# A change to a kernel

A Trainium2 kernel in raw Bass. Each change is traced through the code before it is run; then its result is given, and at the end why.

## The inputs

From the reference program:

~~~python
kernel_name = 'mk_gps_d1_gnn_r8_5834b6'
~~~

The reference program's inputs, by name, type and shape:

~~~text
x: float32 [6250, 256]
src: int32 [106250]
dst: int32 [106250]
L0_gnn_ln_w: float32 [256]
L0_gnn_ln_b: float32 [256]
L0_gnn_W1: float32 [256, 512]
L0_gnn_att_src1: float32 [8, 64]
L0_gnn_att_dst1: float32 [8, 64]
L0_gnn_b1: float32 [512]
L0_gnn_W2: float32 [512, 256]
L0_gnn_att_src2: float32 [1, 256]
L0_gnn_att_dst2: float32 [1, 256]
L0_gnn_b2: float32 [256]
L0_mix_t: float32 [4]
L0_mix_w_qkv: float32 [256, 384]
L0_mix_mem_kv: float32 [2, 4, 32, 4]
L0_mix_w_out: float32 [128, 256]
L0_mix_b_out: float32 [256]
L0_mix_g_out: float32 [256]
L0_mix_g_pre: float32 [256]
L0_ffn_gate_w: float32 [256, 8]
L0_ffn_gate_b: float32 [8]
L0_ffn_w1: float32 [8, 256, 1024]
L0_ffn_b1: float32 [8, 1024]
L0_ffn_w2: float32 [8, 1024, 256]
L0_ffn_b2: float32 [8, 256]
~~~

## The kernel

This version passes the check below. Parts that the changes do not touch are left out, as marked.

~~~python
from contextlib import ExitStack
import math
import concourse.bass as bass
from concourse import mybir
F32 = mybir.dt.float32
I32 = mybir.dt.int32
BF16 = mybir.dt.bfloat16
ALU = mybir.AluOpType
ACT = mybir.ActivationFunctionType
X = mybir.AxisListType.X
RMAX = bass.bass_isa.ReduceOp.max
IndexOn = bass.IndirectOffsetOnAxis
P = 128
N, D = 6250, 256
TILES = -(-N // P)
NP = TILES * P
LAST = N - (TILES - 1) * P
E = 106250
GROUP = 2 * P
GROUPS = -(-E // GROUP)
STEPS = GROUPS + TILES - 1
SLOTS = 2 * STEPS
# ... lines 23 to 25 left out
HALF = 4 * C1 + 4
# ... lines 27 to 29 left out
EPS = 1e-5
# ... lines 31 to 35 left out
EXPERTS, FF = 8, 1024
CAP = -(-5 * N // (4 * EXPERTS))
CT = -(-CAP // P)
ROWX = 2 * D + 4
AT_W, AT_ID = 2 * D, 2 * D + 1
NOBODY = float(1 << 20)
def tiles(eng, first, last, unroll):
    whole = (last - first) // unroll
# ... lines 44 to 47 left out
    else:
        whole = 0
    for s in range(first + whole * unroll, last):
        yield s, s % unroll
def turns(eng, first, last, ring):
    whole = (last - first) // ring
# ... lines 54 to 61 left out
class Chain:
    def __init__(self, eng, sem):
        self.eng, self.sem, self.base, self.n = eng, sem, 0, 0
    def at(self, base):
        self.base, self.n = base, 0
    def link(self, ins):
        self.n += 1
        ins.then_inc(self.sem, 1)
        self.eng.wait_ge(self.sem, self.base + self.n)
    def closed(self, per_step):
        assert self.n == per_step, self.n
def carver(arena):
    taken = [0]
    def place(name, shape):
        n = math.prod(shape[1:])
        part = arena[:, taken[0]:taken[0] + n]
        taken[0] += n
        names = "abcd"[:len(shape) - 1]
        return part.rearrange(f"p ({' '.join(names)}) -> p {' '.join(names)}", **dict(zip(names[1:], shape[2:]))) if len(shape) > 2 else part
    return place
def one(ap, axis, n):
    shape = list(ap.shape)
    shape.insert(axis, n)
    return ap.unsqueeze(axis).to_broadcast(shape)
def gps_program(nc, x, src, dst, ln_w, ln_b, W1, att_s1, att_d1, b1, W2, att_s2, att_d2, b2,
# ... lines 87 to 89 left out
    with root:
# ... lines 91 to 93 left out
        table2 = dram("table2", [NP, ROW2])
        xbuf = dram("xbuf", [EXPERTS * CT * P, ROWX])
# ... lines 96 to 101 left out
        def allocator(stack):
            def sb(name, shape, dt=F32):
                return stack.enter_context(nc.sbuf_tensor(name, shape, dt))
            def sem(name):
                taken.append(nc.alloc_semaphore(name=name))
                return taken[-1]
            return sb, sem
        sb, sem = allocator(root)
        PS = root.enter_context(nc.psum_tensor("PS", [P, 8, 512], F32))
        ident = sb("ident", [P, P])
        iota_row = sb("iota_row", [P, P])
        ones = sb("ones", [P, P])
        mean = sb("mean", [P, TILES])
        rstd = sb("rstd", [P, TILES])
        SRC = sb("SRC", [P, SLOTS], I32)
        DST = sb("DST", [P, SLOTS])
        TK = sb("TK", [1, KT * P], I32)
        AD2 = sb("AD2", [P, TILES, 2])
        unit = sb("unit", [P, TILES])
        dev = locals()
        with ExitStack() as mid:
            sb1, _ = allocator(mid)
# ... lines 124 to 128 left out
            front(nc, allocator, dev)
            ADM = sb1("ADM1", [P, TILES, 2 * H1])
            SELF = sb1("SELF1", [P, TILES, H1])
            ACC = sb1("ACC1", [P, TILES, ROW1])
            walk(nc, allocator, dev, LAYER1, table1, AD1, ADM, SELF, ACC)
            between(nc, allocator, dev, ACC, SELF, AD2)
        recycle()
        weights = sb("weights", [P, 8 * FF + 2 * D + 2 * FF // P])
        carve = carver(weights[:, :])
        w1, w2 = carve("w1", [P, 2, 2, FF]), carve("w2", [P, 2, FF // P, D])
        c2, c1 = carve("c2", [P, 2, D]), carve("c1", [P, 2, FF // P])
        dev.update(c1=c1, c2=c2, w1=w1, w2=w2)
# ... lines 141 to 160 stand in the diff
def front(nc, allocator, dev):
    PS, ident, iota_row, ones, mean, rstd, unit, SRC, DST, TK, AD1 = (dev[k] for k in (
        "PS", "ident", "iota_row", "ones", "mean", "rstd", "unit", "SRC", "DST", "TK", "AD1"))
    W2A, b1c, b1m, table1, x, W1, src, dst = (dev[k] for k in ("W2A", "b1c", "b1m", "table1", "x", "W1", "src", "dst"))
    FROM = [sum(PIECES[:p]) for p in range(len(PIECES) + 1)]
    half = HALF + 8
    whole = TILES - 1
    with ExitStack() as st:
        sb, sem = allocator(st)
        xt = sb("xt", [P, TILES, D])
        Y = sb("Y", [P, 4, D])
        YT = sb("YT", [P, 4, 2, P])
        row = sb("row", [P, 4, ROW1])
# ... lines 174 to 179 left out
        bn = sb("bn", [P, TILES, 6])
        va, ta, nmr = (sb(n, [P, TILES]) for n in ("va", "ta", "nmr"))
        tu, tv = sb("tu", [P, TILES]), sb("tv", [P, TILES])
        att2 = sb("att2", [P, 2, D])
        last_i = sb("last_i", [1, GROUPS], I32)
# ... lines 185 to 193 left out
        blanked, zeroed, consts = sem("x_blanked"), sem("zeroed"), sem("consts")
        own, fold_own, edge_own = sem("norm_own"), sem("fold_own"), sem("edge_own")
        to_root, rooted, scaled = sem("to_root"), sem("rooted"), sem("scaled")
# ... lines 197 to 203 left out
        block = st.enter_context(nc.Block())
        @block.sync
        def _(sp):
# ... lines 207 to 215 left out
            sp.dma_start(xt[0:LAST, whole, :], x[whole * P:N, :]).then_inc(x_in[-1], 16)
            sp.dma_start(W2A[:, :, 1:1 + D], dev["W2"].rearrange("(k p) n -> p k n", p=P)).then_inc(w2_in, 16)
            for j, v in enumerate(("att_s2", "att_d2")):
                sp.dma_start(att2[:, j, :], dev[v].rearrange("a c -> (a c)").partition_broadcast(P)).then_inc(w2_in, 16)
            with nc.allow_non_contiguous_dma(reason="a bias per partition"):
                sp.dma_start(b1c[:, :], dev["b1"].rearrange("(k p) -> p k", p=P)).then_inc(w2_in, 16)
            for t in range(TILES):
                sp.wait_ge(rows_ready, t + 1)
                sp.dma_start(table1[t * P:(t + 1) * P, :], row[:, t % 4, :]).then_inc(rows_stored[t % 4], 16)
# ... lines 225 to 227 left out
        def _(pool):
            pool.memset(xt[:, whole, :], 0.0).then_inc(blanked, 1)
            pool.memset(ident[:, :], 0.0).then_inc(zeroed, 1)
            pool.memset(ones[:, :], 1.0).then_inc(consts, 1)
            pool.wait_ge(zeroed, 1)
            pool.affine_select(out=ident[:, :], in_=ident[:, :], compare_op=ALU.not_equal, fill=1.0,
                               base=0, pattern=[[-1, P]], channel_multiplier=1).then_inc(consts, 1)
            pool.iota(iota_row[:, :], [[1, P]], base=0, channel_multiplier=0,
                      allow_small_or_imprecise_dtypes=True).then_inc(consts, 1)
            pool.iota(grp[:, :], [[1, GROUPS]], base=0, channel_multiplier=0,
                      allow_small_or_imprecise_dtypes=True).then_inc(consts, 1)
            pool.iota(step_f[:, :], [[P, KT]], base=0, channel_multiplier=1,
                      allow_small_or_imprecise_dtypes=True).then_inc(consts, 1)
# ... lines 241 to 263 left out
            def copy(t):
                act.wait_ge(y_turned, t + 1)
                if t > 3:
                    act.wait_ge(tile_done, t - 3)
                act.activation(YT[:, t % 4, :, :], PS[:, 4 + t % 2, 0:2 * P].rearrange("p (k q) -> p k q", k=2), ACT.Copy).then_inc(y_copied, 1)
# ... lines 269 to 282 left out
            def turn(t):
                pe.wait_ge(y_ready, t + 1)
                if t > 1:
                    pe.wait_ge(y_copied, t - 1)
                for k in range(2):
                    last = pe.transpose(PS[:, 4 + t % 2, k * P:(k + 1) * P], Y[:, t % 4, k * P:(k + 1) * P], ident[:, :])
                last.then_inc(y_turned, 1)
# ... lines 290 to 333 left out
            def statistics(p, some):
                a, b = FROM[p], FROM[p + 1]
                if some[0] == a:
                    dve.wait_ge(x_in[p], 32 if b == TILES else 16)
                for t in some:
                    last = dve.bn_stats(bn[:, t, :], xt[:, t, :])
                if some[-1] == b - 1:
                    own_.link(last)
# ... lines 342 to 487 left out
        self.row = row
# ... lines 489 to 493 left out
def walk(nc, allocator, dev, layer, table, AD, ADM, SELF, ACC, arena=None):
    PS, ident, iota_row, ones, SRC, DST, TK = (dev[k] for k in (
        "PS", "ident", "iota_row", "ones", "SRC", "DST", "TK"))
    H, W = layer.heads, layer.wide
# ... lines 498 to 502 left out
    with ExitStack() as st:
        sb, sem = allocator(st)
        place = sb if arena is None else carver(arena)
        G = place(tag + "G", [P, RING, B, layer.row])
        idx = sb(tag + "idx", [P, RING, B], I32)
        S = place(tag + "S", [P, RING, B, P])
# ... lines 509 to 517 left out
        hot = sem(tag + "hot")
# ... lines 519 to 522 left out
        summed = sem(tag + "summed")
        merged = sem(tag + "merged")
        own = sem(tag + "logit_own")
# ... lines 526 to 555 left out
        block = st.enter_context(nc.Block())
        @block.sync
        def _(sp):
            if H == 1:
                sp.wait_ge(blank_ready, 2)
                for e in range(EXPERTS):
                    rows = dev["xbuf"][e * CT * P:(e + 1) * CT * P, :].rearrange("(p j) n -> p j n", p=P)
                    sp.dma_start(rows, one(blank[:, :], 1, CT)).then_inc(cleared, 16)
                sp.wait_ge(cleared, 16 * EXPERTS)
# ... lines 565 to 592 left out
        def _(act):
# ... lines 594 to 600 left out
            def weigh(n, r):
                act.wait_ge(z_ready, n + 1)
                if H == 8:
                    out = G[:, r, :, :].rearrange("p b (a c) -> p b a c", a=2)[:, :, :, 4 * C1:]
                    act.activation(out, Z[:, r % 2, :, :].rearrange("p b (a c) -> p b a c", a=2), ACT.Exp).then_inc(weighed, 1)
                else:
                    act.activation(PW[:, r, :, :], Z[:, r % 2, :, :], ACT.Exp).then_inc(weighed, 1)
            def scale_last(n, r):
                if H == 8:
                    act.wait_ge(weighed, n + 1)
                    for h in range(H):
                        at, w = h // 4 * HALF + h % 4 * C1, h // 4 * HALF + 4 * C1 + h % 4
# ... lines 613 to 617 left out
            for at in range(HALFWAY, TILES, 4):
                some = range(at, min(at + 4, TILES))
                act.activation(ACC[:, some[0]:some[-1] + 1, :], nothing(some), ACT.Copy, scale=0.0).then_inc(zeroed, 1)
            act.wait_ge(flag_ready, 1)
            with act.If(act.value_load(wide[0:1, 0:1], min_val=0, max_val=1) > 0):
                act.activation(xidx[:, :], SRC[:, 0:1], ACT.Copy).then_inc(xstaged, 1)
                for s, _ in tiles(act, 1, SLOTS, 1):
                    act.wait_ge(xfetched, 16 * s)
                    act.activation(xidx[:, :], SRC[:, bass.ds(s, 1)], ACT.Copy).then_inc(xstaged, 1)
# ... lines 627 to 648 left out
        def _(pe):
            def turn(n, r):
                pe.wait_ge(hot, n + 1)
                if not isinstance(n, int) or n > 1:
                    pe.wait_ge(st_ready, n - 1)
                out = PS[:, 4 + r % 2, :].bitcast(BF16)
                for b in range(B):
                    upper = S[:, r, b, :].bitcast(BF16).rearrange("p (q two) -> p q two", two=2)[:, :, 1]
                    last = pe.transpose(out[:, b * P:(b + 1) * P], upper, ident16[:, :])
                last.then_inc(turned, 1)
            def spread_nodes(n, r, t=None):
# ... lines 660 to 663 left out
                for j in range(2):
                    for b in (2 * j, 2 * j + 1):
                        for i in range(3):
                            last = pe.matmul(PS[:, 6 + r % 2, b * 2 * H:(b + 1) * 2 * H], ST[:, r % 2, b, :],
                                             parts[:, i, bass.ds(t[j], 1), :].rearrange("p a b -> p (a b)"), start=i == 0, stop=i == 2)
                last.then_inc(spread, 1)
            def sum_up(n, r, j):
# ... lines 671 to 675 left out
                    pe.wait_ge(merged, k)
                for b in (2 * j, 2 * j + 1):
                    for a in range(layer.banks):
                        if H == 8:
                            lhsT, rhs = S[:, r, b, :], G[:, r, b, a * HALF:(a + 1) * HALF]
                        else:
                            lhsT, rhs = SW[:, r % 2, b, :], G[:, r, b, 1:1 + W]
                        last = pe.matmul(PS[:, 2 * j + a, 0:W // layer.banks], lhsT, rhs, start=b % 2 == 0, stop=b % 2 == 1)
                last.then_inc(summed, 1)
            def step(n, r):
# ... lines 686 to 693 stand in the diff
            pe.matmul(PS[:, 7, 0:2 * H], extc[:, 0:1].to_broadcast([2 * H, P]), ident[0:2 * H, 0:2 * H], start=True, stop=True).then_inc(ext_all, 1)
            pe.wait_ge(flag_ready, 1)
            with pe.If(pe.value_load(wide[0:1, 0:1], min_val=0, max_val=1) > 0):
                for s, _ in tiles(pe, 0, SLOTS, 1):
                    pe.wait_ge(cols, s + 1)
                    for h in range(H):
                        o = PS[:, h // 4, (h % 4) * P:(h % 4 + 1) * P]
                        pe.matmul(o, ones[:, :], diag[:, h, :], start=True, stop=False)
                        last = pe.matmul(o, off[:, :], ident[:, :], start=False, stop=True)
                    last.then_inc(spread_out, 1)
            pe.wait_ge(ident_ready, 1)
            turn(0, 0)
            turn(1, 1)
            pe.wait_ge(parts_ready, 1)
            spread_nodes(0, 0)
            turn(2, 2)
# ... lines 710 to 714 left out
            for n in range(NB - 3, NB):
                for j in range(2):
                    sum_up(n, n % RING, j)
        @block.vector
        def _(dve):
            def one_hot(n, r, slots=range(B)):
                for b in slots:
                    last = dve.tensor_scalar(S[:, r, b, :], iota_row[:, :], DST[:, bass.ds(n * B + b, 1)], None, ALU.is_equal)
                if B - 1 in slots:
                    last.then_inc(hot, 1)
            def logits(n, r, q, between=lambda b: None):
# ... lines 726 to 735 left out
                dve.tensor_tensor(z4, a_src, a_dst, ALU.add).then_inc(own, 1)
                between(0)
                dve.wait_ge(own, 3 * n + 1)
                dve.scalar_tensor_tensor(z, z, SLOPE, z, ALU.mult, ALU.max).then_inc(own, 1)
                between(1)
                dve.wait_ge(own, 3 * n + 2)
                dve.tensor_tensor(z, z, node[:, :, H:2 * H], ALU.subtract).then_inc(own, 1)
                between(2)
                dve.wait_ge(own, 3 * n + 3)
                dve.tensor_scalar(z, z, 1.0, None, ALU.min).then_inc(z_ready, 1)
                between(3)
            def scale(n, r, j):
                dve.wait_ge(weighed, n + 1)
                for b in (2 * j, 2 * j + 1)[:1 if H == 8 and j == 1 else 2]:
                    if H == 8:
                        row = G[:, r, b, :].rearrange("p (a c) -> p a c", a=2)
# ... lines 752 to 757 left out
            def merge(k, j):
                t = tile_of(dve, k)
                dve.wait_ge(summed, k + 1)
# ... lines 761 to 851 left out
        self.loop, self.step, self.base = loop, step, base
# ... lines 853 to 869 left out
    whole = (last - first) // unroll
# ... lines 871 to 880 left out
    at = first
# ... lines 882 to 889 left out
        at = body + depth
    for n in places(eng, at, last, 6):
        yield n, None, None, 0
def walk2(nc, allocator, dev, table, AD, ADM, SELF, ACC, XR, rings):
    PS, ident, iota_row, ones, SRC, DST, TK = (dev[k] for k in (
        "PS", "ident", "iota_row", "ones", "SRC", "DST", "TK"))
    mean, rstd, unit, x, xbuf = (dev[k] for k in ("mean", "rstd", "unit", "x", "xbuf"))
# ... lines 897 to 903 left out
    with ExitStack() as st:
        sb, sem = allocator(st)
        place = carver(rings)
        G = place("w1_G", [P, RING, B, ROW2])
        SW = place("w1_SW", [P, 2, B, P])
        S = place("w1_S", [P, HOT, B, P // 2]).bitcast(BF16)
# ... lines 910 to 917 left out
        staged, hot, turned, st_ready, spread, z_ready, weighed, scaled, summed, merged, own, ident_ready, split, parts_ready, released = (
            sem("w1_" + n) for n in ("staged", "hot", "turned", "st_ready", "spread", "z_ready", "weighed", "scaled", "summed", "merged",
                                     "logit_own", "ident16_ready", "split", "parts_ready", "released"))
# ... lines 921 to 955 left out
        r1, nmr, nmu, ss = (sb(n, [P, TILES]) for n in ("mix_r1", "mix_nmr", "mix_nmu", "mix_ss"))
# ... lines 957 to 968 left out
        block = st.enter_context(nc.Block())
# ... lines 970 to 1036 left out
            def weigh(n, r):
                act.wait_ge(z_ready, n + 1)
                act.activation(PW[:, r, :, :], Z[:, r % 2, :, :], ACT.Exp).then_inc(weighed, 1)
# ... lines 1040 to 1049 left out
                def copy(t):
                    if t.among(TILES):
                        act.wait_ge(a_turned, t.n + 1)
                        if not t.fixed or t.base > 1:
                            act.wait_ge(a_kv, t.n - 1)
                        act.activation(YTA[:, t.slot(2), :, :], PS[:, 1, 0:2 * P].rearrange("p (k q) -> p k q", k=2), ACT.Copy).then_inc(a_yt, 1)
# ... lines 1056 to 1075 left out
                def copy(g):
                    if g.among(PAIRS):
                        rows, j = (LAST + MEM, 1) if g.fixed and g.base == PAIRS - 1 else (P, 2)
                        act.wait_ge(b_turned, g.n + 1)
                        if not g.fixed or g.base > 1:
                            act.wait_ge(b_used, g.n - 1)
                        act.activation(EK[0:rows, g.slot(2), 0:j, :], PS[0:rows, 1, 0:j * P].rearrange("p (j c) -> p j c", j=j), ACT.Copy).then_inc(b_ek, 1)
# ... lines 1083 to 1094 left out
                def copy(t):
                    if t.among(TILES):
                        act.wait_ge(c_turned, t.n + 1)
                        if not t.fixed or t.base > 0:
                            act.wait_ge(c_q, t.n)
                        act.activation(YT[:, :, :], PS[:, 1, 0:2 * P].rearrange("p (k q) -> p k q", k=2), ACT.Copy).then_inc(c_yt, 1)
# ... lines 1101 to 1171 left out
            def turn(n, r, h):
                pe.wait_ge(hot, n + 1)
                if not isinstance(n, int) or n > 1:
                    pe.wait_ge(st_ready, n - 1)
                out = PS[:, 4 + r % 2, :].bitcast(BF16)
                for b in range(B):
                    last = pe.transpose(out[:, b * P:(b + 1) * P], S[:, h, b, :], ident16[:, :])
                last.then_inc(turned, 1)
# ... lines 1180 to 1190 left out
            def sum_up(n, r, j):
                k = 2 * n + j
                pe.wait_ge(scaled, k + 1)
                if not isinstance(n, int) or k > 1:
                    pe.wait_ge(merged, k)
                for b in (2 * j, 2 * j + 1):
                    last = pe.matmul(PS[:, 2 * j, 0:W], SW[:, r % 2, b, :], G[:, r, b, 1:1 + W], start=b % 2 == 0, stop=b % 2 == 1)
                last.then_inc(summed, 1)
# ... lines 1199 to 1534 left out
def between(nc, allocator, dev, ACC, SELF, AD2):
    PS, ident, table1, table2 = (dev[k] for k in ("PS", "ident", "table1", "table2"))
# ... lines 1537 to 1541 left out
    with ExitStack() as st:
        sb, sem = allocator(st)
        RD = sb("RD", [P, TILES, H1])
        HR = sb("HR", [P, 4, ROW1])
# ... lines 1546 to 1548 left out
        row = sb("row2", [P, 4, ROW2])
        own, units = sem("f_own"), sem("f_units")
        mine_in = [sem(f"mine_in{u}") for u in range(4)]
        mine_scaled, mine_added, summed, q_ready = sem("mine_scaled"), sem("mine_added"), sem("f_summed"), sem("f_q_ready")
# ... lines 1553 to 1555 left out
        block = st.enter_context(nc.Block())
# ... lines 1557 to 1607 left out
            def quotient(t):
                if on_vector(t):
                    dve.wait_ge(summed, t // 4 + 1)
                else:
                    dve.wait_ge(mine_added, t - t // 4 + 1)
                o4 = by_head(HP[:, t % RING, :])
                dve.tensor_tensor(o4, o4, one(RD[:, t, :].rearrange("p (a h) -> p a h", a=2), 3, C1), ALU.mult).then_inc(q_ready, 1)
# ... lines 1615 to 1650 left out
        def _(act):
            def exps(g, k):
# ... lines 1653 to 1656 left out
                act.activation(EX[:, i % 4, 0:n], PS[:, i % BANKS, 0:n], ACT.Exp, bias=b1c[:, k:k + 1]).then_inc(ex_ready, 1)
# ... lines 1658 to 1663 left out
            def store(t):
                act.wait_ge(rows_ready, t + 1)
                act.dma_start(table2[t * P:(t + 1) * P, :], row[:, t % 4, :]).then_inc(stored[t % 4], 16)
# ... lines 1667 to 1669 left out
            for g in range(GR):
                mine = members(g)
# ... lines 1672 to 1680 left out
        def _(pe):
            def turn(g, k):
                i, who = FT * g + k, members(g)
                pe.wait_ge(q_ready, who[-1] + 1)
                if i >= BANKS:
                    pe.wait_ge(r_ready, i - BANKS + 1)
                for j, t in enumerate(who):
                    last = pe.transpose(PS[:, i % BANKS, j * P:(j + 1) * P], HP[:, t % RING, k * P:(k + 1) * P], ident[:, :])
                last.then_inc(turned, 1)
            def product(t):
                g, j = t // 4, t % 4
                pe.wait_ge(el_ready, FT * g + FT)
                if t > 1:
                    pe.wait_ge(rows_ready, t - 1)
                for k in range(FT):
                    last = pe.matmul(PS[:, BANKS + t % 2, 0:ROW2], ELT[:, g % 2, k, j * P:(j + 1) * P], W2A[:, k, :],
                                     start=k == 0, stop=k == FT - 1)
                last.then_inc(rows_done, 1)
            for k in range(FT):
                turn(0, k)
            for g in range(GR):
                mine = members(g)
                if g + 1 < GR:
                    turn(g + 1, 0)
                    turn(g + 1, 1)
                for j, t in enumerate(mine):
# ... lines 1707 to 1721 stand in the diff
            def fetch(t, u):
# ... lines 1723 to 1825 stand in the diff
                pe.wait_ge(xn_ready, t + 1)
                if t > 1:
                    pe.wait_ge(xnt_ready, t - 1)
# ... lines 1829 to 1936 stand in the diff
    KF = FF // P
    CH = [(0, 512), (512, CAP - 512)]
    REST = CAP - (CT - 1) * P
    with ExitStack() as st:
        sb, sem = allocator(st)
        XB = sb("XB", [P, 2, CT, ROWX])
        XT = sb("XT", [P, 2, CT * P])
        HT = sb("HT", [P, KF, CAP])
        who = sb("who", [P, 2, CT], I32)
        Y = sb("Ye", [P, 4, D])
        CL = sb("CL", [P, 2, D])
        YX = sb("YX", [P, 2, D])
        number = sb("numb", [P, 2, D], I32)
        finite = sb("fini", [P, 2, D], I32)
# ... lines 1951 to 1954 left out
        turned, copied, up, relu, down, own, o_ready = (sem("e_" + n) for n in ("turned", "copied", "up", "relu", "down", "own", "o_ready"))
        y_ready, who_ready = sem("e_y_ready"), sem("e_who_ready")
        block = st.enter_context(nc.Block())
# ... lines 1958 to 1961 left out
        def _(sp):
            def load_rows(e, u):
                sp.dma_start(XB[:, u, :, :], xbuf[bass.ds(e * CAP, CT * P), :].rearrange("(j p) n -> p j n", p=P)).then_inc(rows_in[u], 16)
# ... lines 1965 to 1972 left out
        def _(pe):
            def turn(e, u):
# ... lines 1975 to 1984 left out
            def widen(e, u):
                pe.wait_ge(copied, 4 * e + 4)
                pe.wait_ge(weights_in[u], (e - u) * 32 + 64)
# ... lines 1988 to 2018 left out
        def _(act):
            for e, u in tiles(act, 0, EXPERTS, 2):
                act.wait_ge(weights_in[u], (e - u) * 32 + 64)
                for c, (at, n) in enumerate(CH):
                    for f in range(KF):
                        act.wait_ge(up, 2 * KF * e + KF * c + f + 1)
                        act.activation(HT[:, f, at:at + n], PS[:, 2 + f % 2, 0:n], ACT.Relu, bias=c1[:, u, f:f + 1]).then_inc(relu, 1)
        @block.gpsimd
        def _(pool):
            for e, u in tiles(pool, 0, EXPERTS, 2):
                pool.wait_ge(who_ready, 2 * e + 2)
                for j in range(CT):
                    pool.wait_ge(o_ready, CT * e + j + 1)
                    pool.sem_inc(released, 1)
                    pool.indirect_dma_start(out, IndexOn(ap=who[:, u, j:j + 1], axis=0), O[:, j % 4, :], None,
                                            bounds_check=N - 1, oob_is_err=False).then_inc(scattered[j % 4], 16)
# ... lines 2035 to 2039 left out
            def copy(e):
                for i in range(4):
                    dve.wait_ge(turned, 4 * e + i + 1)
                    dve.tensor_copy(XT[:, :, 2 * i * P:2 * (i + 1) * P].rearrange("p k (j q) -> p j k q", j=2),
                                    PS[:, i % 2, :].rearrange("p (j k q) -> p j k q", j=2, k=2)).then_inc(copied, 1)
# ... lines 2045 to 2113 left out
~~~

## The check

Each version is built for the chip and then run in the instruction-level simulator with its race detector on. The run must end, and the outputs must be finite and agree with the reference within bounds. A version can fail by a data race, a semaphore race, a deadlock, NaN or inf, wrong values, a read of memory that it has not written, or a refusal by the build. The simulator fills memory that was never written with NaN and refuses most reads of bytes that still belong to an earlier tile.

## Change 1, to the kernel above

~~~diff
--- before.py
+++ after.py
@@ -141,20 +141,14 @@
         with ExitStack() as tokens:
             sbt, _ = allocator(tokens)
             XR = sbt("XR", [P, TILES, ROWX])
-            bn1 = DST[:, 0:6 * TILES].rearrange("p (t a) -> p t a", a=6)
             with ExitStack() as mid:
                 sb2, _ = allocator(mid)
                 ADM = sb2("ADM2", [P, TILES, 2])
                 SELF = sb2("SELF2", [P, TILES, 1])
                 ACC = sb2("ACC2", [P, TILES, D + 1])
                 walk2(nc, allocator, dev, table2, AD2, ADM, SELF, ACC, XR, weights[:, :])
-                residual(nc, allocator, dev, ACC, SELF, XR, bn1)
-            put = sbt("put", [P, TILES], I32)
-            weights_in = [sem(f"weights_in{u}") for u in range(2)]
-            LG = sbt("LG", [P, TILES, EXPERTS])
-            gate(nc, allocator, dev, XR, bn1, LG, weights_in)
-            route(nc, allocator, dev, LG, XR, put)
-            dispatch(nc, allocator, dev, XR, put)
+                weights_in = [sem(f"weights_in{u}") for u in range(2)]
+                deliver(nc, allocator, dev, ACC, SELF, XR, weights_in)
         experts(nc, allocator, dev, weights_in)
         return dev
 PIECES = (4, 13, 16, 16)
@@ -686,8 +680,8 @@
                 t = tiles_of(pe, n + 2)
                 sum_up(n, r, 0)
                 spread_nodes(n + 2, (r + 2) % RING, t)
+                sum_up(n, r, 1)
                 turn(n + 3, (r + 3) % RING)
-                sum_up(n, r, 1)
             pe.wait_ge(ext_ready, 1)
             pe.transpose(PS[0:2 * H, 6, 0:P], ext[:, :], ident[:, :]).then_inc(ext_turned, 1)
             pe.wait_ge(ext_most, 1)
@@ -1707,15 +1701,45 @@
                     product(t)
                     if j < 2 and g + 1 < GR:
                         turn(g + 1, j + 2)
-def residual(nc, allocator, dev, ACC, SELF, XR, bn):
-    table2 = dev["table2"]
+def load_weights(sp, dev, e, u, done):
+    def at(a):
+        return a[bass.ds(e, 1)]
+    sp.dma_start(dev["w1"][:, u, :, :], at(dev["ew1"]).rearrange("a (k p) f -> p (a k) f", p=P)).then_inc(done, 16)
+    sp.dma_start(dev["c1"][:, u, :], at(dev["eb1"]).rearrange("a (k p) -> p (a k)", p=P)).then_inc(done, 16)
+    sp.dma_start(dev["c2"][:, u, :], at(dev["eb2"]).rearrange("a n -> (a n)").partition_broadcast(P)).then_inc(done, 16)
+    sp.dma_start(dev["w2"][:, u, :, :], at(dev["ew2"]).rearrange("a (k p) n -> p (a k) n", p=P)).then_inc(done, 16)
+PARTS = (9, 13, 13, 9, 5)
+def deliver(nc, allocator, dev, ACC, SELF, XR, weights_in):
+    PS, ident, ones, iota_row, table2, xbuf, out = (dev[k] for k in ("PS", "ident", "ones", "iota_row", "table2", "xbuf", "out"))
+    AT = [sum(PARTS[:g]) for g in range(len(PARTS) + 1)]
+    LASTG = len(PARTS) - 1
+    NOWHERE = float(1 << 20)
+    assert AT[-1] == TILES
     with ExitStack() as st:
         sb, sem = allocator(st)
         HR = sb("HR2", [P, 4, ROW2])
         RD = dev["rstd"]
-        own = sem("r_own")
-        summed, x1_ready = sem("r_summed"), sem("r_x1_ready")
+        bn = dev["DST"][:, 0:6 * TILES].rearrange("p (t a) -> p t a", a=6)
+        m1, r1, va, ta, nm = (sb(n, [P, TILES]) for n in ("m1", "r1_", "va1", "ta1", "nm1"))
+        GW = sb("GW", [P, 2, EXPERTS])
+        gb = sb("gb", [P, EXPERTS])
+        XNT = sb("XNT", [P, 4, 2, P])
+        lmax, choice, psum_, place, full = (sb(n, [P, TILES]) for n in ("lmax", "choice", "psum_", "place", "full"))
+        spare = carver(dev["SRC"][:, :].bitcast(F32))
+        EXL, OH = spare("EXL", [P, TILES, EXPERTS]), spare("OH", [P, TILES, EXPERTS])
+        LG = dev["DST"][:, 6 * TILES:(6 + EXPERTS) * TILES].rearrange("p (t e) -> p t e", e=EXPERTS)
+        CU = sb("CU", [P, TILES, EXPERTS])
+        BASE = sb("BASE", [P, len(PARTS), EXPERTS])
+        MORE = sb("MORE", [P, EXPERTS])
+        put = sb("put", [P, TILES], I32)
+        tri = sb("tri", [P, P])
+        lane = sb("lane", [P, 1])
         mine_in = [sem(f"r_mine_in{u}") for u in range(4)]
+        summed, x1_ready, own, record = sem("r_summed"), sem("r_x1_ready"), sem("r_own"), sem("r_record")
+        to_root, rooted, loaded = sem("g_to_root"), sem("g_rooted"), sem("g_loaded")
+        xn_ready, xn_turned, xnt_ready, lg_done = sem("xn_ready"), sem("xn_turned"), sem("xnt_ready"), sem("lg_done")
+        shifted, exped, hot, counted, put_ready, consts = (sem("t_" + n) for n in ("shifted", "exped", "hot", "counted", "put", "consts"))
+        placed, written = [sem(f"d_placed{r}") for r in range(4)], sem("d_written")
         block = st.enter_context(nc.Block())
         @block.sync
         def _(sp):
@@ -1723,103 +1747,151 @@
                 sp.dma_start(HR[:, u, :], table2[bass.ds(t * P, P), :]).then_inc(mine_in[u], 16)
             for t in range(4):
                 fetch(t, t)
+            sp.dma_start(GW[:, :, :], dev["gate_w"].rearrange("(k p) e -> p k e", p=P)).then_inc(loaded, 16)
+            sp.dma_start(gb[:, :], dev["gate_b"].partition_broadcast(P)).then_inc(loaded, 16)
             for t, u in tiles(sp, 4, TILES, 4):
                 sp.wait_ge(summed, t - 3)
                 fetch(t, u)
+            with nc.allow_non_contiguous_dma(reason="a bias per partition"):
+                for e in range(2):
+                    load_weights(sp, dev, e, e, weights_in[e])
+            sp.wait_ge(written, 16 * (len(PARTS) + 1))
         @block.gpsimd
         def _(pool):
-            pool.iota(XR[:, :, AT_ID], [[P, TILES]], base=0, channel_multiplier=1, allow_small_or_imprecise_dtypes=True)
-            pool.memset(XR[:, :, AT_ID + 1:], 0.0)
+            pool.iota(XR[:, :, AT_ID], [[P, TILES]], base=0, channel_multiplier=1, allow_small_or_imprecise_dtypes=True).then_inc(record, 1)
+            pool.memset(XR[:, :, AT_ID + 1:], 0.0).then_inc(record, 1)
+            pool.iota(lane[:, :], [[0, 1]], base=0, channel_multiplier=1, allow_small_or_imprecise_dtypes=True).then_inc(consts, 1)
+            pool.affine_select(out=tri[:, :], in_=ones[:, :], compare_op=ALU.is_gt, fill=0.0,
+                               base=0, pattern=[[1, P]], channel_multiplier=-1).then_inc(consts, 1)
+            pool.wait_ge(record, 2)
+            for g in range(len(PARTS)):
+                pool.wait_ge(xn_ready, AT[g + 1])
+                pool.wait_ge(put_ready, g + 1)
+                for t in range(AT[g], AT[g + 1]):
+                    pool.indirect_dma_start(xbuf, IndexOn(ap=put[:, t:t + 1], axis=0), XR[:, t, :], None,
+                                            bounds_check=EXPERTS * CAP - 1, oob_is_err=False).then_inc(placed[t % 4], 16)
+            for r in range(4):
+                pool.wait_ge(placed[r], 16 * len(range(r, TILES, 4)))
         @block.vector
         def _(dve):
             own_ = Chain(dve, own)
             own_.link(dve.tensor_tensor(RD[:, :], ACC[:, :, D], SELF[:, :, 0], ALU.add))
             own_.link(dve.reciprocal(RD[:, :], RD[:, :]))
-            def row(what, t):
-                return what[:, bass.ds(t, 1), :].rearrange("p a b -> p (a b)")
             def x1(t):
-                return XR[:, bass.ds(t, 1), D:2 * D].rearrange("p a b -> p (a b)")
-            def mine(t):
-                return ACC[:, bass.ds(t, 1), 0:D].rearrange("p a b -> p (a b)")
-            def total(t, u):
-                dve.wait_ge(mine_in[u], (t - u) * 4 + 16)
-                dve.scalar_tensor_tensor(mine(t), HR[:, u, 1:D + 1], row(SELF, t), mine(t), ALU.mult, ALU.add).then_inc(summed, 1)
+                return XR[:, t, D:2 * D]
+            def total(t):
+                dve.wait_ge(mine_in[t % 4], 16 * (t // 4) + 16)
+                dve.scalar_tensor_tensor(ACC[:, t, 0:D], HR[:, t % 4, 1:D + 1], SELF[:, t, :], ACC[:, t, 0:D], ALU.mult, ALU.add).then_inc(summed, 1)
             def quotient(t):
                 dve.wait_ge(summed, t + 1)
-                dve.scalar_tensor_tensor(x1(t), mine(t), RD[:, bass.ds(t, 1)], x1(t), ALU.mult, ALU.add).then_inc(x1_ready, 1)
+                dve.scalar_tensor_tensor(x1(t), ACC[:, t, 0:D], RD[:, t:t + 1], x1(t), ALU.mult, ALU.add).then_inc(x1_ready, 1)
             def statistics(t):
                 dve.wait_ge(x1_ready, t + 1)
-                dve.bn_stats(row(bn, t), x1(t))
-            total(0, 0)
-            total(1, 1)
-            quotient(0)
-            for t in range(2, TILES):
-                total(t, t % 4)
-                quotient(t - 1)
-                statistics(t - 2)
-            quotient(TILES - 1)
-            statistics(TILES - 2)
-            statistics(TILES - 1)
-def load_weights(sp, dev, e, u, done):
-    def at(a):
-        return a[bass.ds(e, 1)]
-    sp.dma_start(dev["w1"][:, u, :, :], at(dev["ew1"]).rearrange("a (k p) f -> p (a k) f", p=P)).then_inc(done, 16)
-    sp.dma_start(dev["c1"][:, u, :], at(dev["eb1"]).rearrange("a (k p) -> p (a k)", p=P)).then_inc(done, 16)
-    sp.dma_start(dev["c2"][:, u, :], at(dev["eb2"]).rearrange("a n -> (a n)").partition_broadcast(P)).then_inc(done, 16)
-    sp.dma_start(dev["w2"][:, u, :, :], at(dev["ew2"]).rearrange("a (k p) n -> p (a k) n", p=P)).then_inc(done, 16)
-def gate(nc, allocator, dev, XR, bn, LG, weights_in):
-    PS, ident = dev["PS"], dev["ident"]
-    with ExitStack() as st:
-        sb, sem = allocator(st)
-        m1 = sb("m1", [P, TILES])
-        r1 = sb("r1_", [P, TILES])
-        va = sb("va1", [P, TILES])
-        ta = sb("ta1", [P, TILES])
-        GW = sb("GW", [P, 2, EXPERTS])
-        gb = sb("gb", [P, EXPERTS])
-        XNT = sb("XNT", [P, 4, 2, P])
-        own, to_root, rooted, loaded = sem("g_own"), sem("g_to_root"), sem("g_rooted"), sem("g_loaded")
-        xn_ready, xn_turned, xnt_ready = sem("xn_ready"), sem("xn_turned"), sem("xnt_ready")
-        lg_done, lg_ready = sem("lg_done"), sem("lg_ready")
-        block = st.enter_context(nc.Block())
-        @block.sync
-        def _(sp):
-            sp.dma_start(GW[:, :, :], dev["gate_w"].rearrange("(k p) e -> p k e", p=P)).then_inc(loaded, 16)
-            sp.dma_start(gb[:, :], dev["gate_b"].partition_broadcast(P)).then_inc(loaded, 16)
-            with nc.allow_non_contiguous_dma(reason="a bias per partition"):
-                for e in range(2):
-                    load_weights(sp, dev, e, e, weights_in[e])
-        @block.vector
-        def _(dve):
-            own_ = Chain(dve, own)
-            moments(dve, own_, bn, m1, va, ta)
-            own_.link(dve.tensor_scalar(ta[:, :], va[:, :], EPS, None, ALU.add))
-            dve.engine_nop().then_inc(to_root, 1)
-            dve.wait_ge(rooted, 1)
-            own_.link(dve.reciprocal(r1[:, :], ta[:, :]))
-            def norm(t):
-                dve.tensor_scalar(XR[:, t, 0:D], XR[:, t, D:2 * D], m1[:, t:t + 1], r1[:, t:t + 1],
-                                  ALU.subtract, ALU.mult).then_inc(xn_ready, 1)
-            def logits(t):
-                dve.wait_ge(lg_done, t + 1)
-                dve.tensor_tensor(LG[:, t, :], PS[:, 2 + t % 2, 0:EXPERTS], gb[:, :], ALU.add).then_inc(lg_ready, 1)
-            for t in range(4):
-                norm(t)
-            dve.wait_ge(loaded, 32)
-            for t in range(4, TILES):
-                norm(t)
-                logits(t - 4)
-            for t in range(TILES - 4, TILES):
-                logits(t)
+                return dve.bn_stats(bn[:, t, :], x1(t))
+            def sums(g):
+                a, b = AT[g], AT[g + 1]
+                for t in range(a + 2 if g else 0, b + 2):
+                    if t < TILES:
+                        total(t)
+                    if 0 < t <= TILES:
+                        quotient(t - 1)
+                    if t > 1:
+                        last = statistics(t - 2)
+                own_.link(last)
+            def moment(g):
+                s = slice(AT[g], AT[g + 1])
+                moments(dve, own_, bn[:, s, :], m1[:, s], va[:, s], ta[:, s])
+                dve.tensor_scalar(ta[:, s], va[:, s], EPS, None, ALU.add).then_inc(to_root, 1)
+            def invert(g):
+                s = slice(AT[g], AT[g + 1])
+                dve.wait_ge(rooted, g + 1)
+                own_.link(dve.reciprocal(r1[:, s], ta[:, s]))
+                dve.scalar_tensor_tensor(nm[:, s], m1[:, s], -1.0, r1[:, s], ALU.mult, ALU.mult).then_inc(to_root, 1)
+            def choose(g):
+                s, w = slice(AT[g], AT[g + 1]), PARTS[g]
+                if g == 0:
+                    dve.wait_ge(loaded, 32)
+                dve.wait_ge(lg_done, AT[g + 1])
+                own_.link(dve.tensor_tensor(LG[:, s, :], PS[:, 2 + g % 2, 0:w * EXPERTS].rearrange("p (t e) -> p t e", e=EXPERTS),
+                                            one(gb[:, :], 1, w), ALU.add))
+                own_.link(dve.tensor_reduce(lmax[:, s], LG[:, s, :], X, ALU.max))
+                dve.tensor_tensor(EXL[:, s, :], LG[:, s, :], one(lmax[:, s], 2, EXPERTS), ALU.subtract).then_inc(shifted, 1)
+                own_.link(dve.tensor_tensor(OH[:, s, :], LG[:, s, :], one(lmax[:, s], 2, EXPERTS), ALU.is_equal))
+                number = one(iota_row[:, 0:EXPERTS], 1, w)
+                own_.link(dve.tensor_scalar(CU[:, s, :], OH[:, s, :], -float(EXPERTS), float(EXPERTS), ALU.mult, ALU.add))
+                own_.link(dve.tensor_tensor(CU[:, s, :], CU[:, s, :], number, ALU.add))
+                own_.link(dve.tensor_reduce(choice[:, s], CU[:, s, :], X, ALU.min))
+                own_.link(dve.tensor_tensor(OH[:, s, :], number, one(choice[:, s], 2, EXPERTS), ALU.is_equal))
+                dve.engine_nop().then_inc(hot, 1)
+                if g < LASTG:
+                    own_.link(dve.tensor_reduce(MORE[:, :], OH[:, s, :].rearrange("p t e -> p e t"), X, ALU.add))
+                    own_.link(dve.tensor_tensor(BASE[:, g + 1, :], BASE[:, g, :], MORE[:, :], ALU.add))
+                dve.wait_ge(exped, g + 1)
+                own_.link(dve.tensor_reduce(psum_[:, s], EXL[:, s, :], X, ALU.add))
+                own_.link(dve.reciprocal(XR[:, s, AT_W], psum_[:, s]))
+            def assign(g):
+                s, w = slice(AT[g], AT[g + 1]), PARTS[g]
+                dve.wait_ge(counted, g + 1)
+                own_.link(dve.tensor_tensor(CU[:, s, :], PS[:, 4 + g % 2, 0:w * EXPERTS].rearrange("p (t e) -> p t e", e=EXPERTS), OH[:, s, :], ALU.mult))
+                own_.link(dve.tensor_reduce(place[:, s], CU[:, s, :], X, ALU.add))
+                own_.link(dve.tensor_scalar(full[:, s], place[:, s], float(CAP), NOWHERE, ALU.is_ge, ALU.mult))
+                own_.link(dve.scalar_tensor_tensor(place[:, s], choice[:, s], float(CAP), place[:, s], ALU.mult, ALU.add))
+                own_.link(dve.tensor_tensor(place[:, s], place[:, s], full[:, s], ALU.add))
+                if g == LASTG:
+                    own_.link(dve.tensor_scalar(lane[:, :], lane[:, :], float(LAST), NOWHERE, ALU.is_ge, ALU.mult))
+                    own_.link(dve.tensor_tensor(place[:, TILES - 1:TILES], place[:, TILES - 1:TILES], lane[:, :], ALU.add))
+                dve.tensor_copy(put[:, s], place[:, s]).then_inc(put_ready, 1)
+            dve.wait_ge(consts, 2)
+            own_.link(dve.memset(BASE[:, 0, :], 0.0))
+            for g in range(len(PARTS)):
+                sums(g)
+                moment(g)
+                if g == 0 or g == LASTG:
+                    invert(g)
+                if g > 0:
+                    choose(g - 1)
+                if 0 < g < LASTG:
+                    invert(g)
+                if g > 0:
+                    assign(g - 1)
+            choose(LASTG)
+            assign(LASTG)
         @block.scalar
         def _(act):
-            act.wait_ge(to_root, 1)
-            act.activation(ta[:, :], ta[:, :], ACT.Sqrt).then_inc(rooted, 1)
-            for t in range(TILES):
+            def norm(t):
+                act.activation(XR[:, t, 0:D], XR[:, t, D:2 * D], ACT.Identity, bias=nm[:, t:t + 1], scale=r1[:, t:t + 1]).then_inc(xn_ready, 1)
+            def copy(t):
                 act.wait_ge(xn_turned, t + 1)
                 if t > 3:
                     act.wait_ge(lg_done, t - 3)
                 act.activation(XNT[:, t % 4, :, :], PS[:, t % 2, 0:2 * P].rearrange("p (k q) -> p k q", k=2), ACT.Copy).then_inc(xnt_ready, 1)
+            def weigh(g):
+                s = slice(AT[g], AT[g + 1])
+                act.wait_ge(shifted, g + 1)
+                act.activation(EXL[:, s, :], EXL[:, s, :], ACT.Exp).then_inc(exped, 1)
+            for g in range(len(PARTS)):
+                a, b = AT[g], AT[g + 1]
+                s = slice(a, b)
+                act.wait_ge(to_root, 2 * g + 1)
+                act.activation(ta[:, s], ta[:, s], ACT.Sqrt).then_inc(rooted, 1)
+                if g < LASTG:
+                    act.dma_start(out[a * P:b * P, :].rearrange("(t p) n -> p t n", p=P), XR[:, s, D:2 * D]).then_inc(written, 16)
+                else:
+                    act.dma_start(out[a * P:(b - 1) * P, :].rearrange("(t p) n -> p t n", p=P), XR[:, a:b - 1, D:2 * D]).then_inc(written, 16)
+                    act.dma_start(out[(b - 1) * P:N, :], XR[0:LAST, b - 1, D:2 * D]).then_inc(written, 16)
+                if 0 < g < LASTG:
+                    weigh(g - 1)
+                act.wait_ge(to_root, 2 * g + 2)
+                norm(a)
+                norm(a + 1)
+                if g == LASTG:
+                    weigh(g - 1)
+                for t in range(a + 2, b):
+                    norm(t)
+                    copy(t - 2)
+                copy(b - 2)
+                copy(b - 1)
+            weigh(LASTG)
         @block.tensor
         def _(pe):
             def turn(t):
@@ -1829,108 +1901,32 @@
                 for k in range(2):
                     last = pe.transpose(PS[:, t % 2, k * P:(k + 1) * P], XR[:, t, k * P:(k + 1) * P], ident[:, :])
                 last.then_inc(xn_turned, 1)
-            def product(t):
+            def product(t, g):
+                at = (t - AT[g]) * EXPERTS
                 pe.wait_ge(xnt_ready, t + 1)
-                if t > 1:
-                    pe.wait_ge(lg_ready, t - 1)
                 for k in range(2):
-                    last = pe.matmul(PS[:, 2 + t % 2, 0:EXPERTS], XNT[:, t % 4, k, :], GW[:, k, :], start=k == 0, stop=k == 1)
+                    last = pe.matmul(PS[:, 2 + g % 2, at:at + EXPERTS], XNT[:, t % 4, k, :], GW[:, k, :], start=k == 0, stop=k == 1)
                 last.then_inc(lg_done, 1)
+            def count(g):
+                a, b, w = AT[g], AT[g + 1], PARTS[g]
+                pe.wait_ge(hot, g + 1)
+                place_ = PS[:, 4 + g % 2, 0:w * EXPERTS]
+                pe.matmul(place_, tri[:, :], OH[:, a:b, :].rearrange("p t e -> p (t e)"), start=True, stop=False)
+                pe.matmul(place_.rearrange("p (t e) -> p t e", e=EXPERTS), ones[:, :], one(BASE[:, g, :], 1, w), start=False, stop=False)
+                for i in range(w - 1):
+                    later = place_[:, (i + 1) * EXPERTS:].rearrange("p (t e) -> p t e", e=EXPERTS)
+                    last = pe.matmul(later, ones[:, :], one(OH[:, a + i, :], 1, w - 1 - i), start=False, stop=i == w - 2)
+                last.then_inc(counted, 1)
             pe.wait_ge(loaded, 32)
-            turn(0)
-            turn(1)
-            for t in range(2, TILES):
-                turn(t)
-                product(t - 2)
-            for t in (TILES - 2, TILES - 1):
-                product(t)
-def route(nc, allocator, dev, LG, XR, put):
-    PS, ones, iota_row = dev["PS"], dev["ones"], dev["iota_row"]
-    with ExitStack() as st:
-        sb, sem = allocator(st)
-        lmax = sb("lmax", [P, TILES])
-        EXL = sb("EXL", [P, TILES, EXPERTS])
-        OH = sb("OH", [P, TILES, EXPERTS])
-        CU = sb("CU", [P, TILES, EXPERTS])
-        TOT = sb("TOT", [P, EXPERTS, TILES])
-        INC = sb("INC", [P, EXPERTS, TILES])
-        onesT = sb("onesT", [P, TILES])
-        tri = sb("tri", [P, P])
-        lane = sb("lane", [P, 1])
-        choice, psum_, place, kept, full = (sb(n, [P, TILES]) for n in ("choice", "psum_", "place", "kept", "full"))
-        own, consts, shifted, exped = sem("t_own"), sem("t_consts"), sem("t_shifted"), sem("t_exped")
-        hot, counted = sem("t_hot"), sem("counted")
-        block = st.enter_context(nc.Block())
-        NOWHERE = float(1 << 20)
-        @block.gpsimd
-        def _(pool):
-            pool.memset(onesT[:, :], 1.0).then_inc(consts, 1)
-            pool.iota(lane[:, :], [[0, 1]], base=0, channel_multiplier=1, allow_small_or_imprecise_dtypes=True).then_inc(consts, 1)
-            pool.affine_select(out=tri[:, :], in_=ones[:, :], compare_op=ALU.is_gt, fill=0.0,
-                               base=0, pattern=[[1, P]], channel_multiplier=-1).then_inc(consts, 1)
-        @block.scalar
-        def _(act):
-            act.wait_ge(shifted, 1)
-            act.activation(EXL[:, :, :], EXL[:, :, :], ACT.Exp).then_inc(exped, 1)
-        @block.tensor
-        def _(pe):
-            pe.wait_ge(consts, 3)
-            pe.wait_ge(hot, 1)
-            oh = OH[:, :, :].rearrange("p t e -> p (t e)")
-            pe.matmul(PS[:, 0, 0:TILES * EXPERTS], tri[:, :], oh, start=True, stop=True)
-            pe.matmul(PS[:, 1, 0:TILES * EXPERTS], ones[:, :], oh, start=True, stop=True).then_inc(counted, 1)
-        @block.vector
-        def _(dve):
-            own_ = Chain(dve, own)
-            own_.link(dve.tensor_reduce(lmax[:, :], LG[:, :, :], X, ALU.max))
-            dve.tensor_tensor(EXL[:, :, :], LG[:, :, :], one(lmax[:, :], 2, EXPERTS), ALU.subtract).then_inc(shifted, 1)
-            own_.link(dve.tensor_tensor(OH[:, :, :], LG[:, :, :], one(lmax[:, :], 2, EXPERTS), ALU.is_equal))
-            number = one(iota_row[:, 0:EXPERTS], 1, TILES)
-            own_.link(dve.tensor_scalar(CU[:, :, :], OH[:, :, :], -float(EXPERTS), float(EXPERTS), ALU.mult, ALU.add))
-            own_.link(dve.tensor_tensor(CU[:, :, :], CU[:, :, :], number, ALU.add))
-            own_.link(dve.tensor_reduce(choice[:, :], CU[:, :, :], X, ALU.min))
-            own_.link(dve.tensor_tensor(OH[:, :, :], number, one(choice[:, :], 2, EXPERTS), ALU.is_equal))
-            dve.engine_nop().then_inc(hot, 1)
-            dve.wait_ge(exped, 1)
-            own_.link(dve.tensor_reduce(psum_[:, :], EXL[:, :, :], X, ALU.add))
-            own_.link(dve.reciprocal(XR[:, :, AT_W], psum_[:, :]))
-            dve.wait_ge(consts, 3)
-            dve.wait_ge(counted, 1)
-            own_.link(dve.tensor_copy(TOT[:, :, :], PS[:, 1, 0:TILES * EXPERTS].rearrange("p (t e) -> p e t", e=EXPERTS)))
-            for e in range(EXPERTS):
-                own_.link(dve.tensor_tensor_scan(INC[:, e, :], onesT[:, :], TOT[:, e, :], 0.0, ALU.mult, ALU.add))
-            own_.link(dve.tensor_tensor(INC[:, :, :], INC[:, :, :], TOT[:, :, :], ALU.subtract))
-            own_.link(dve.tensor_tensor(CU[:, :, :], PS[:, 0, 0:TILES * EXPERTS].rearrange("p (t e) -> p t e", e=EXPERTS),
-                                        INC[:, :, :].rearrange("p e t -> p t e"), ALU.add))
-            own_.link(dve.tensor_tensor(CU[:, :, :], CU[:, :, :], OH[:, :, :], ALU.mult))
-            own_.link(dve.tensor_reduce(place[:, :], CU[:, :, :], X, ALU.add))
-            own_.link(dve.tensor_scalar(kept[:, :], place[:, :], float(CAP), None, ALU.is_lt))
-            own_.link(dve.scalar_tensor_tensor(place[:, :], choice[:, :], float(CAP), place[:, :], ALU.mult, ALU.add))
-            own_.link(dve.tensor_scalar(full[:, :], kept[:, :], -NOWHERE, NOWHERE, ALU.mult, ALU.add))
-            own_.link(dve.tensor_tensor(place[:, :], place[:, :], full[:, :], ALU.add))
-            own_.link(dve.tensor_scalar(lane[:, :], lane[:, :], float(LAST), NOWHERE, ALU.is_ge, ALU.mult))
-            own_.link(dve.tensor_tensor(place[:, TILES - 1:TILES], place[:, TILES - 1:TILES], lane[:, :], ALU.add))
-            own_.link(dve.tensor_copy(put[:, :], place[:, :]))
-def dispatch(nc, allocator, dev, XR, put):
-    xbuf, out = dev["xbuf"], dev["out"]
-    with ExitStack() as st:
-        sb, sem = allocator(st)
-        placed, written = [sem(f"d_placed{r}") for r in range(4)], sem("d_written")
-        block = st.enter_context(nc.Block())
-        @block.sync
-        def _(sp):
-            whole = TILES - 1
-            for c in range(0, whole, 8):
-                sp.dma_start(out[c * P:(c + 8) * P, :].rearrange("(t p) n -> p t n", p=P), XR[:, c:c + 8, D:2 * D]).then_inc(written, 16)
-            sp.dma_start(out[whole * P:N, :], XR[0:LAST, whole, D:2 * D]).then_inc(written, 16)
-            sp.wait_ge(written, 16 * (whole // 8 + 1))
-        @block.gpsimd
-        def _(pool):
-            for t in range(TILES):
-                pool.indirect_dma_start(xbuf, IndexOn(ap=put[:, t:t + 1], axis=0), XR[:, t, :], None,
-                                        bounds_check=EXPERTS * CAP - 1, oob_is_err=False).then_inc(placed[t % 4], 16)
-            for r in range(4):
-                pool.wait_ge(placed[r], 16 * len(range(r, TILES, 4)))
+            pe.wait_ge(consts, 2)
+            for g in range(len(PARTS)):
+                a, b = AT[g], AT[g + 1]
+                for t in range(a, b):
+                    turn(t)
+                    if t > a:
+                        product(t - 1, g)
+                product(b - 1, g)
+                count(g)
 def experts(nc, allocator, dev, weights_in):
     PS, ident, xbuf, out = (dev[k] for k in ("PS", "ident", "xbuf", "out"))
     w1, w2, c1, c2 = (dev[k] for k in ("w1", "w2", "c1", "c2"))
~~~

### Trace

1. The hunks in order.
 - Hunk 1 drops `put`, `LG`, `bn1` and four calls, and calls `deliver` while ADM2, SELF2 and ACC2 are still allocated; `weights_in` is made there too.
 - Hunk 2, in `walk`, moves `sum_up(n, r, 1)` ahead of `turn(n + 3, ...)` on the tensor queue.
 - Hunk 3 opens `deliver`: buffers, LG and bn in DST, EXL and OH in SRC, new semaphores.
 - Hunk 4 holds the sync, gpsimd, vector and scalar programs over `PARTS`.
 - Hunk 5 holds the tensor program: banks 0-1 transposes, 2-3 logits, 4-5 counts.

2. Do the aliases fit? GROUPS = ceil(106250/256) = 416, STEPS = 416+48 = 464, SLOTS = 928. bn takes DST columns 0..293 and LG 294..685. EXL and OH take 2·392 = 784 of SRC. Both fit, and bn, LG, EXL and OH are written inside `deliver` before they are read. The edge lists had their use in `walk2`, whose block has ended.

3. Space, in bytes per partition.
 - Standing: ident, iota_row and ones 1536; mean and rstd 392; SRC and DST 7424; AD2 392; unit 196; weights 8720·4 = 34880; XR 49·516·4 = 101136; ADM2, SELF2 and ACC2 392+196+50372. Sum 196916. TK is KT·P words, KT not printed; four (464 steps over 128) would give 2048.
 - New: HR2 with ROW2 near 258 is 4128; ten [P, TILES] fp32 tensors 1960; XNT 4096; CU 1568; tri 512; BASE 160; put 196; GW, gb, MORE and lane 132. Sum 12752.
 - Total about 211716 against about 208 KiB, the usable size the Trainium skill's SBUF page gives. About 1.2 KiB remains, on two constants that are left out, so the total cannot be settled. It fits on these numbers.

4. Sums by group. AT = 0, 9, 22, 35, 44, 49. For g=0, t runs 0..10: total(0..10), quotient(0..9), statistics(0..8). For g=1, t starts at 11: total(11), quotient(10), statistics(9). For g=4, t runs 46..50: at 49 quotient(48) and statistics(47); at 50 only statistics(48). Every tile is done once. `fetch` waits `summed >= t - 3`, so HR slot t%4 is free; `mine_in` reaches 16·(t//4)+16. These agree.

5. Can `to_root` be met by the wrong increment? Vector order is moment0, invert0, moment1, choose0, invert1, assign0, ..., moment4, invert4, choose3, assign3, choose4, assign4. All increments come from that engine in that order, so 2g+1 is moment g and 2g+2 is invert g. r1 is linked before nm raises the semaphore. Scalar's norm after `to_root, 2 * g + 2` sees both.

6. Deadlock between vector, scalar and tensor, middle trip g=2? Scalar: sqrt of group 2 after moment2, out DMA, `weigh(1)` waiting `shifted >= 2`. Vector in choose1 waits `lg_done >= 22`: products 9..21 need copies 9..21, issued in scalar's previous trip. choose1 raises shifted and hot, then waits exped 2, which weigh(1) gives. invert2 follows and scalar goes on.
 Last trip g=4: invert4 comes before choose3, and scalar does norm(44) and norm(45) before `weigh(3)`. choose3 needs lg_done 44, from group 3 only. Tensor sits in count(3) on hot 4, which choose3 raises before its exped wait. `copy(44)` waits for a transpose after that count, and is issued after weigh(3). No cycle.

7. The removed `lg_ready` wait: who stops products of g+2 from overwriting bank 2+g%2 while choose g reads it? Product 35 (g=3, bank 3) needs norm(35), hence invert3, hence choose2 and earlier choose1, whose LG read is linked. Product 44 (g=4, bank 2) needs invert4, in trip 4, after choose2 in trip 3. Closed by the chain through `to_root`. Counts: count(g) waits hot g+1 from choose g, which comes after assign(g-2) has linked its read of bank 4+g%2. Closed likewise.

8. Zero regions. Each product is a two-matmul group finished before the next `start`; clearing bits keeps the data. In count, `start=True` covers all w·8 columns and later matmuls add onto subsets. Only the last 8 columns get `stop=True`; the PSUM page says last_mm has no observable effect. For g=0, w=9, i runs 0..7, the last with one tile left. Widths are at most 104 columns.

9. Is the count right? tri is strict (m > p). BASE[:, g] holds per-partition sums of earlier groups, and ones sums it over partitions. BASE[0] is set by the linked memset. BASE[g+1] is written in choose g and linked before hot g+2. Overflow gives +2^20, and pad lanes of the last tile too, beyond EXPERTS*CAP-1.

10. Scatter. Pool waits record 2, xn_ready AT[g+1] and put_ready g+1. The AT_W reciprocal is linked before put is written. Out DMAs read columns D..2D, which only quotient writes, finished before moment g. `written`: 4+2 = 6 DMAs = 96 = 16·(5+1). Final placed waits are full counts.

11. lane and tri: consts 2 is awaited by vector and tensor. GW: tensor waits loaded 32. gb: choose0 waits the same. `nm` is -m1·r1, so Identity gives the same norm. Scalar's [P,1] scale and bias are allowed operands. Vector inputs from PSUM are one per instruction, and Pool never touches PSUM.

12. load_weights now runs beside ACC. w1 and w2 lie in `weights`, last used as walk2's rings, whose block is over. Each slot gets 64, and experts waits (e-u)·32+64.

13. Hunk 2. sum_up(n, r, 1) waits `scaled` 2n+2 and `merged` 2n+1. Could scaling of n wait on turn(n+3)? Vector's `scale` waits `weighed, n + 1`, which needs z_ready n+1 and so spread of n, earlier on the queue. `scale_last` waits only `weighed` in its printed lines. The order of the ST copy on its engine is left out; that copy of n+3 placed ahead of the scaling of n would make a cycle. The printed waits show none.

14. `moments` with slices is left out; it takes its arrays as arguments. front also works in pieces, so sliced arguments look possible.

15. Weighing. Nothing printed fails. The riskiest new access is the logits bank reuse without `lg_ready`, closed by `act.wait_ge(to_root, 2 * g + 2)` and invert following choose(g-2) in vector order. Residual risks, in the order they would be met, are the tight space (H) and the reordered sum in `walk` (D). The forecast is that the version passes.

Verdict before the run: it passes the check (chance of passing: 73 in 100).

### Result

The version passed the check. It also gave the right result on a Trainium2 chip.

## Why change 1 passed

A near version failed with a data race:

~~~text
RaceCondition: Single-core race (core 0)
READ(HR2) without proper synchronization with prior op WRITE(HR2) that updates r_mine_in1 to 64, but this READ only waited on r_mine_in1 >= 48 since its last clear or decrement (52 increments before that are not counted). The prior op is SDMA packets on HWDGE queue of SP (qSPDynamicHW) engines 0,1,2,3,4,5,6,7,8,9,10,11,12,13,14,15 (#199 on engine 0).
[cut]
~~~

From that version to this one:

~~~diff
--- before.py
+++ after.py
@@ -1791,18 +1791,11 @@
             def sums(g):
                 a, b = AT[g], AT[g + 1]
-                if g == 0:
-                    total(0)
-                    total(1)
-                    quotient(0)
-                for t in range(max(a, 2), min(b + 2, TILES)):
-                    total(t)
-                    if t - 1 < b:
+                for t in range(a + 2 if g else 0, b + 2):
+                    if t < TILES:
+                        total(t)
+                    if 0 < t <= TILES:
                         quotient(t - 1)
-                    if t - 2 < b:
+                    if t > 1:
                         last = statistics(t - 2)
-                if b == TILES:
-                    quotient(b - 1)
-                    statistics(b - 2)
-                    last = statistics(b - 1)
                 own_.link(last)
             def moment(g):
~~~

The most fragile place is `sums(g)`. `total(t)` must run exactly once per tile, because `summed` is both its progress count and the leave that sync takes in `sp.wait_ge(summed, t - 3)` before refilling slot t%4 of HR2. The line that keeps this is `for t in range(a + 2 if g else 0, b + 2)`: group 0 totals tiles 0 to 10 and group 1 starts at 11.

The near version used `range(max(a, 2), min(b + 2, TILES))`. Group 0 also totalled 0 to 10, but group 1 began at 9, so tiles 9 and 10 were totalled twice.

The first `total(9)` brings `summed` to 10, which lets `fetch(13)` overwrite slot 1 and raise `r_mine_in1` to 64. The second `total(9)` waits only for 16 * (9 // 4) + 16 = 48. Those are the message's two values. The message does not name the tile, but only tile 9 waits for 48 on `r_mine_in1`, and its first total must finish before `fetch(13)`, so the reader is the second `total(9)`.

The code gives the deciding rule: a ring slot may be freed for its next fill only after the last read of the fill it holds. The message shows the checker reporting a READ that only waited for 48 as not synchronized with the WRITE that updates `r_mine_in1` to 64. From the code, ACC of tiles 9 and 10 would also have taken a second addition, from whatever row the slot then held, and `quotient(8)` would have run twice; the run did not get to show this.

The trace in hindsight. Step 4 decided it: it ran groups 0, 1 and 4 by hand and found every tile "done once", with `fetch` refilling the slot only after its reader. Step 7 closed the other real risk, the removed `lg_ready` wait. The space sum recounts to 196916 + 2048 + 12752 = 211716. Step 3 rested on a guessed KT and ROW2, step 13 on the left-out ST copy, step 14 on the left-out `moments`. The pass settles step 3's space doubt. The chip's right result supports the order in `walk`.

To carry over. When a per-tile loop is cut into groups with a software-pipeline lead, list the tiles at each group boundary and check that each stage runs once per tile, above all where its semaphore also frees a DMA ring slot.
